# A change to a kernel

A Trainium2 kernel in raw Bass. Each change is traced through the code before it is run; then its result is given, and at the end why.

## The inputs

From the reference program:

~~~python
kernel_name = 'mk_gnn_ffn_d1_gnn_r8_d09e81'
~~~

The reference program's inputs, by name, type and shape:

~~~text
x: float32 [384, 1024]
src: int32 [6144]
dst: int32 [6144]
edge_type_5: int32 [6144]
L0_gnn_edge_type_weights: float32 [4]
L0_gnn_wq: float32 [1024, 1024]
L0_gnn_bq: float32 [1024]
L0_gnn_wk: float32 [1024, 1024]
L0_gnn_bk: float32 [1024]
L0_gnn_wv: float32 [1024, 1024]
L0_gnn_bv: float32 [1024]
L0_gnn_wiq: float32 [1024, 1024]
L0_gnn_biq: float32 [1024]
L0_gnn_wik: float32 [1024, 1024]
L0_gnn_bik: float32 [1024]
L0_gnn_wiv: float32 [1024, 1024]
L0_gnn_biv: float32 [1024]
L0_gnn_wo: float32 [1024, 1024]
L0_gnn_bo: float32 [1024]
L0_ffn_ln_g: float32 [1024]
L0_ffn_ln_b: float32 [1024]
L0_ffn_router_w: float32 [1024, 8]
L0_ffn_eg: float32 [8, 1024]
L0_ffn_eb: float32 [8, 1024]
L0_ffn_W1: float32 [8, 1024, 512]
L0_ffn_b1: float32 [8, 512]
L0_ffn_W2: float32 [8, 1024, 512]
L0_ffn_b2: float32 [8, 512]
L0_ffn_Wo: float32 [8, 512, 1024]
L0_ffn_bo: float32 [8, 1024]
~~~

## The kernel

This version passes the check below. Parts that the changes do not touch are left out, as marked.

~~~python
from contextlib import ExitStack, contextmanager
import numpy as np
import concourse.bass as bass
from concourse import mybir
from concourse.alu_op_type import AluOpType as ALU
F32 = mybir.dt.float32
F32R = mybir.dt.float32r
F16 = mybir.dt.float16
I32 = mybir.dt.int32
U32 = mybir.dt.uint32
ACT = mybir.ActivationFunctionType
AX = mybir.AxisListType.X
P = 128
N = 384
NT = N // P
D = 1024
KT = D // P
HEADS = 16
HD = D // HEADS
EDGES = 6144
EG = EDGES // P
NE = 8
# ... lines 23 to 28 left out
CW = 512
CE = CK * CW
GNN_CHUNKS = 7 * 4
# ... lines 32 to 34 left out
WIN = 2
PIECE = 12
# ... lines 37 to 44 left out
EXPERT_ORDER = expert_order()
CHUNKS = GNN_CHUNKS + len(EXPERT_ORDER)
RAWS = 7
OUT_LAST = GNN_CHUNKS - 1
LNB_FREE = OUT_LAST + 8
XF_FREE = LNB_FREE + 1
# ... lines 51 to 53 left out
FIRST = GNN_CHUNKS + 5
LAST = (NE - 2, NE - 1)
# ... lines 56 to 61 left out
def gnn_ffn(nc, x, src, dst, ety, srcb, dstb, ew, wg, bcols, bo, lng, lnb, lnbc_in, rw, egc, ebc, wf, b1, b2, be, out):
    ctx = ExitStack()
    with ctx:
        def sem(name):
            return ctx.enter_context(nc.semaphore(name))
        def psum(name, shape, dt=F32):
            return ctx.enter_context(nc.psum_tensor(name, shape, dt))
        def sb(stack, name, shape, dt):
            return stack.enter_context(nc.sbuf_tensor(name, shape, dt))
# ... lines 71 to 73 left out
        ident = sb(ctx, "ident", [P, P], F32)
        small = sb(ctx, "small", [P, 70], F32)
        gbias = sb(ctx, "gbias", [P, 6, KT], F32)
        gnn = ExitStack()
        with gnn:
            xt_hi = sb(gnn, "xt_hi", [P, KT, N], F32R)
            xt_lo = sb(gnn, "xt_lo", [P, KT, N], F32R)
            t_hi = sb(gnn, "t_hi", [P, KT, N], F32R)
            t_lo = sb(gnn, "t_lo", [P, KT, N], F32R)
            v_hi = sb(gnn, "v_hi", [P, NT, D], F32R)
            v_lo = sb(gnn, "v_lo", [P, NT, D], F32R)
            mask8 = sb(gnn, "mask8", [P, NT, N], F32)
            with ExitStack() as early:
                xin = sb(early, "xin", [P, NT, D], F32)
                src_i = sb(early, "src_i", [P, 2, PIECE * P], I32)
# ... lines 89 to 106 stand in the diff
            raw5 = sb(ffn, "raw5", [P, CE], F32)
            lngb, lnbb = raw5[:, 0:D], raw5[:, D:2 * D]
            x2sg = sb(ffn, "x2sg", [P, 2 * CW], F32)
            x2c, sg, bob = x2sg[:, 0:CW], x2sg[:, CW:2 * CW], x2sg[:, 0:D]
            with ExitStack() as last:
                yg = sb(last, "yg", [P, 2 * NT, D], F32)
            xg = sb(ffn, "xg", [P, 2, D], F32)
            xg_hi = sb(ffn, "xg_hi", [P, 2, KT, P], F32R)
            xg_lo = sb(ffn, "xg_lo", [P, 2, KT, P], F32R)
            hi.append(sb(ffn, "hi3", [P, CE], F32R))
            lo.append(sb(ffn, "lo3", [P, CE], F32R))
# ... lines 118 to 131 stand in the diff
            hh = sb(ffn, "hh", [P, CW], F32)
            with ExitStack() as router2:
                slot_oh = sb(router2, "slot_oh", [P, NE, NT, P], F16)
            ht_hi = sb(ffn, "ht_hi", [P, 2, HT, P], F32R)
# ... lines 136 to 145 stand in the diff
            slots16 = sb(ffn, "slots16", [P, P], F16)
            tok16 = sb(ffn, "tok16", [P, NT], F16)
            slot_tok = sb(ffn, "slot_tok", [P, NE], U32)
            most = sb(ffn, "most", [P, 1], I32)
            over_cols = sb(ffn, "over_cols", [P, 2, KT], F32)
            lnbc, bw = over_cols[:, 0, :], over_cols[:, 1, :]
            rows_u = sb(ffn, "rows_u", [P, 2, NT], U32)
            xstat = sb(ffn, "xstat", [P, NT, 2, 6], F32)
# ... lines 154 to 160 left out
        B = [ps[:, i, :] for i in range(8)]
        raw_ready = [sem(f"raw_ready{s}") for s in range(RAWS)]
        hi_done, lo_done, chunk_used = sem("hi_done"), sem("lo_done"), sem("chunk_used")
        x_in = [sem(f"x_in{t}") for t in range(NT)]
        edges_in, bias_in, keys_in = sem("edges_in"), sem("bias_in"), [sem("keys_in0"), sem("keys_in1")]
        consts_ready = sem("consts_ready")
        stats_ready, rstd_ready, pool_chain = sem("stats_ready"), sem("rstd_ready"), sem("pool_chain")
        normed, x_turned, x_hi, x_lo = sem("normed"), sem("x_turned"), sem("x_hi"), sem("x_lo")
        dve_chain, act_chain = sem("dve_chain"), sem("act_chain")
        bank_hi, group_evacuated = sem("bank_hi"), sem("group_evacuated")
        types_ready, base_filled, base_ready, base_stored = sem("types_ready"), sem("base_filled"), sem("base_ready"), sem("base_stored")
# ... lines 172 to 178 stand in the diff
        stored = sem("stored")
        ffn_in, rows_in, ffn_consts, rows_ready = sem("ffn_in"), sem("rows_in"), sem("ffn_consts"), sem("rows_ready")
        resid_ready, var_ready, fr_ready, z_ready = sem("resid_ready"), sem("var_ready"), sem("fr_ready"), sem("z_ready")
        xf_turned, xft_ready, logits_ready, z_stored = sem("xf_turned"), sem("xft_ready"), sem("logits_ready"), sem("z_stored")
        gap_ready, gates_ready, sel_ready, pos_ready = sem("gap_ready"), sem("gates_ready"), sem("sel_ready"), sem("pos_ready")
        slot_oh_ready, tok_summed, tok_ready, rows_u_ready = sem("slot_oh_ready"), sem("tok_summed"), sem("tok_ready"), sem("rows_u_ready")
        u_ready, bw_ready, dve_scaled = sem("u_ready"), sem("bw_ready"), sem("dve_scaled")
        gathered, sel_set = [sem("gathered0"), sem("gathered1")], sem("sel_set")
        xg_turned, xg_scaled, xg_hi_done, xg_lo_done = sem("xg_turned"), sem("xg_scaled"), sem("xg_hi_done"), sem("xg_lo_done")
        x2_clipped, silu_done, h_ready, h_turned, ht_hi_done, ht_lo_done = (
            sem("x2_clipped"), sem("silu_done"), sem("h_ready"), sem("h_turned"), sem("ht_hi_done"), sem("ht_lo_done"))
        y_ready, y_stored = sem("y_ready"), [sem("y_stored0"), sem("y_stored1")]
        y_rows_in = [[sem(f"y_rows_in{j}_{t}") for t in range(NT)] for j in range(2)]
        last_oh, last_oh_turned, last_oh_ready = sem("last_oh"), sem("last_oh_turned"), sem("last_oh_ready")
        slot_gates, y_half, y_hi_done, y_lo_done = sem("slot_gates"), sem("y_half"), sem("y_hi_done"), sem("y_lo_done")
        rows_scaled, tile_added, last_summed, out_ready = sem("rows_scaled"), sem("tile_added"), sem("last_summed"), sem("out_ready")
        most_ready, over_raw, over_cols_in = sem("most_ready"), [sem(f"over_raw{s}") for s in range(3)], sem("over_cols_in")
        over_w_hi, over_w_lo, over_expert, over_z_in = sem("over_w_hi"), sem("over_w_lo"), sem("over_expert"), sem("over_z_in")
        over_sel, over_turned, over_hi, over_lo = sem("over_sel"), sem("over_turned"), sem("over_hi"), sem("over_lo")
        over_up, over_clipped, over_silu, over_h = sem("over_up"), sem("over_clipped"), sem("over_silu"), sem("over_h")
        over_scaled, over_h_turned, over_h_hi, over_h_lo, over_down, over_added = (
            sem("over_scaled"), sem("over_h_turned"), sem("over_h_hi"), sem("over_h_lo"), sem("over_down"), sem("over_added"))
        over_dve = sem("over_dve")
# ... lines 202 to 204 left out
            return f0(e) + (2 if e == 0 else 0)
        stat = small[:, 0:36].rearrange("p (t k) -> p t k", t=NT)
# ... lines 207 to 215 stand in the diff
        GATHERS = [(0, 0), (0, 1), (1, 0), (1, 1), (2, 0), (2, 1)]
        YG_SLOT = [0, 2, 4, 1, 3, 5]
        last_rows = raws[RAW[UP_LAST]][:, 0:2 * NT * P].rearrange("p (e t s) -> p e t s", e=2, t=NT)
        last_slots = hi[SLOT[UP_LAST]][:, D:D + 2 * NT * P].rearrange("p (e t s) -> p e t s", e=2, t=NT)
        y_hi = [hi[SLOT[c]][:, 0:D] for c in (UP_LAST, UP_LAST + 1)]
        y_lo = [lo[SLOT[c]][:, 0:D] for c in (UP_LAST, UP_LAST + 1)]
# ... lines 222 to 236 left out
        def crowded(engine, at_end=None):
# ... lines 238 to 246 left out
        def _(sp):
            xv = x.rearrange("(t p) d -> p t d", p=P)
            for t in range(NT):
                sp.dma_start(xin[:, t, :], xv[:, t, :]).then_inc(x_in[t], 16)
            def load(c):
                if raw_before(c) is not None:
                    wait_lo(sp, raw_before(c))
                srcw = wg[c] if c < GNN_CHUNKS else wf[EXPERT_ORDER[c - GNN_CHUNKS][0], EXPERT_ORDER[c - GNN_CHUNKS][1]]
                sp.dma_start(raws[RAW[c]], srcw).then_inc(raw_ready[RAW[c]], 16)
            for c in range(GNN_CHUNKS + 2):
                load(c)
                if c == 3:
                    sp.wait_ge(base_ready, 1)
                    sp.dma_start(mask_rows, mask8[:, :, :]).then_inc(base_stored, 16)
            sp.wait_ge(score_ready, NT * HEADS)
            for t in range(NT):
# ... lines 263 to 271 stand in the diff
            for c in (GNN_CHUNKS + 2, GNN_CHUNKS + 4, GNN_CHUNKS + 5):
                load(c)
            sp.wait_ge(rows_ready, 1)
            load(GNN_CHUNKS + 3)
            for t in range(NT):
                sp.wait_ge(z_ready, t + 1)
# ... lines 278 to 289 stand in the diff
                if c == XF_FREE:
                    sp.wait_ge(sel_set, 1)
                load(c)
            with crowded(sp, at_end=(over_added, NE * (NT - 1))) as e:
                sp.wait_ge(over_expert, e + 1)
                sp.wait_ge(over_sel, e + 1)
                for j in range(EXP_CHUNKS):
                    if j >= 3:
                        sp.wait_ge(over_w_lo, e * EXP_CHUNKS + (j - 2))
                    sp.dma_start(raws[j % 3], wf[bass.ds(e, 1), j].rearrange("o p c -> (o p) c")).then_inc(over_raw[j % 3], 16)
                for j, a in enumerate((egc, ebc)):
                    sp.dma_start(over_cols[:, j, :], a[:, bass.ds(e, 1), :].rearrange("p o k -> p (o k)")).then_inc(over_cols_in, 16)
                for t in range(1, NT):
                    if t > 1:
                        sp.wait_ge(over_turned, e * (NT - 1) + (t - 1))
                    sp.dma_start(xg[:, 1, :], zbuf[t * P:(t + 1) * P, :]).then_inc(over_z_in, 16)
            for n in range(2 * NT):
                rows, cut = slice(n % NT * P, (n % NT + 1) * P), slice(n // NT * CW, (n // NT + 1) * CW)
                sp.wait_ge(out_ready, n + 1)
                sp.dma_start(out[rows, cut], xres[:, n % NT, cut]).then_inc(stored, 16)
            sp.wait_ge(stored, 16 * 2 * NT)
        @block.gpsimd
        def _(pool):
            chain = [0]
            def link(ins):
                chain[0] += 1
                ins.then_inc(pool_chain, 1)
                pool.wait_ge(pool_chain, chain[0])
# ... lines 318 to 322 left out
            pool.affine_select(out=later[:, :], in_=later[:, :], compare_op=ALU.is_gt, fill=0.0, base=0,
                               pattern=[[1, WIN * P]], channel_multiplier=-1).then_inc(consts_ready, 1)
# ... lines 325 to 335 left out
            for g in range(EG):
# ... lines 337 to 339 left out
                pool.indirect_dma_start(out=mbuf[:, :], out_offset=bass.IndirectOffsetOnAxis(ap=bits[:, 1, g:g + 1], axis=0),
                                        in_=colf[:, 5, g:g + 1], in_offset=None).then_inc(scattered, 16)
            pool.wait_ge(scattered, 16 * EG)
            pool.dma_start(mask8[:, :, :], mask_rows).then_inc(mask_in, 16)
# ... lines 344 to 355 left out
            pool.iota(r8[:, 10, :, :], pattern=[[0, NT], [-1, NE]], base=NE, channel_multiplier=0,
                      allow_small_or_imprecise_dtypes=True).then_inc(ffn_consts, 1)
# ... lines 358 to 366 stand in the diff
            add_bias(0)
            pool.wait_ge(o_ready, HEADS)
            pool.memset(brow_f[:, :], 0.0).then_inc(rows_in, 1)
            for t in range(1, NT):
                add_bias(t)
            for t in range(NT):
                pool.wait_ge(var_ready, 2 * t + 1)
                pool.tensor_tensor(fr[:, t, 4:5], fr[:, t, 0:1], halfneg, ALU.pow).then_inc(fr_ready, 1)
                pool.wait_ge(var_ready, 2 * t + 2)
                link(pool.tensor_tensor(fr[:, t, 6:7], fr[:, t, 1:2], halfneg, ALU.pow))
                pool.tensor_tensor(fr[:, t, 5:6], fr[:, t, 3:4], fr[:, t, 6:7], ALU.mult).then_inc(fr_ready, 1)
            def gather_rows(n):
                t, j = GATHERS[n]
                pool.indirect_dma_start(out=yg[:, YG_SLOT[n], :], out_offset=None, in_=ybuf[:, :],
                                        in_offset=bass.IndirectOffsetOnAxis(ap=rows_u[:, j, t:t + 1], axis=0)).then_inc(y_rows_in[j][t], 16)
            def gather_tokens(e, par):
# ... lines 383 to 389 stand in the diff
            pool.wait_ge(tok_ready, 2)
            gather_tokens(1, 1)
# ... lines 392 to 420 left out
        def _(act):
            for j, a in enumerate((src, dst, ety)):
                act.dma_start(cols[:, j, :], a).then_inc(edges_in, 16)
            act.dma_start(gbias[:, :, :], bcols).then_inc(bias_in, 16)
            act.dma_start(ewb[:, 0, :], ew.partition_broadcast(P)).then_inc(bias_in, 16)
# ... lines 426 to 430 left out
            def split_hi(c):
                act.wait_ge(raw_ready[RAW[c]], 16 * raw_loads(c))
                if before(c):
                    act.wait_ge(chunk_used, before(c))
                act.activation(hi[SLOT[c]][:, :], raws[RAW[c]], ACT.Copy).then_inc(hi_done, 1)
            chain = [0]
            def link(ins):
                chain[0] += 1
                ins.then_inc(act_chain, 1)
                act.wait_ge(act_chain, chain[0])
# ... lines 441 to 446 left out
            def evac(i):
# ... lines 448 to 455 left out
                for b in range(4):
                    o = 4 * h + b
                    act.activation(to[:, o, :], banks(group)[b][:, 0:N], ACT.Identity,
                                   bias=gbias[:, m, o:o + 1]).then_inc(bank_hi, 1)
            for i in range(12):
                split_hi(2 * i + 2)
                split_hi(2 * i + 3)
                if i == 0:
                    act.wait_ge(bias_in, 32)
                    link(act.activation(ewb[:, 1, :], ewb[:, 0, :], ACT.Abs))
                    link(act.activation(ewb[:, 1, :], ewb[:, 1, :], ACT.Exp, scale=-1.0))
                    act.activation(ewb[:, 1, :], ewb[:, 1, :], ACT.Ln, bias=1.0).then_inc(types_ready, 1)
                if i < 4:
                    keys(i)
                evac(i)
# ... lines 471 to 493 stand in the diff
                if t:
                    act.wait_ge(logits_ready, t)
# ... lines 496 to 504 stand in the diff
            act.activation(r3[:, 9, :], r3[:, 7, :], ACT.Sigmoid, scale=-1.0).then_inc(gates_ready, 1)
            def scale_tokens(e, par):
                for a in range(2):
                    if e == 0 and a == 1:
                        act.wait_ge(dve_scaled, 1)
                        act.sem_inc(xg_scaled, 1)
                        act.activation(xg_hi[:, par, 4:8, :].rearrange("p k n -> p (k n)"), xg[:, par, CW:D], ACT.Copy).then_inc(xg_hi_done, 1)
# ... lines 512 to 527 left out
            for e in range(NE):
                nxt = [k if FIRST <= k < CHUNKS else None for k in range(f0(e) + 3, f0(e) + 9)]
# ... lines 530 to 547 left out
            act.activation(y_hi[0], y[:, 0, :], ACT.Copy, scale=slot_gate[:, 0:1]).then_inc(y_hi_done, 1)
            act.wait_ge(most_ready, 1)
            for n in (4, 5):
                t, j = GATHERS[n]
                act.wait_ge(y_rows_in[j][t], 16)
                act.activation(yg[:, YG_SLOT[n], :], yg[:, YG_SLOT[n], :], ACT.Copy, scale=r3[:, 8 + j, t:t + 1]).then_inc(rows_scaled, 1)
            for half in range(2):
                act.wait_ge(y_half, half + 1)
                act.wait_ge(chunk_used, UP_LAST + 2)
                act.activation(y_hi[1][:, half * CW:(half + 1) * CW], y[:, 1, half * CW:(half + 1) * CW], ACT.Copy,
                               scale=slot_gate[:, 1:2]).then_inc(y_hi_done, 1)
            with crowded(act) as e:
                act.wait_ge(over_expert, e + 1)
                for j in range(EXP_CHUNKS):
                    act.wait_ge(over_raw[j % 3], e * 32 + 16 * (j // 3 + 1))
                    act.activation(hi[j][:, :], raws[j % 3], ACT.Copy).then_inc(over_w_hi, 1)
# ... lines 564 to 578 left out
        def _(dve):
            chain = [0]
            def link(ins):
                chain[0] += 1
                ins.then_inc(dve_chain, 1)
                dve.wait_ge(dve_chain, chain[0])
            def split_lo(c):
                dve.wait_ge(hi_done, c + 1)
                dve.tensor_tensor(lo[SLOT[c]][:, :], raws[RAW[c]], f32(hi[SLOT[c]][:, :]), ALU.subtract).then_inc(lo_done, 1)
# ... lines 588 to 592 left out
            def x_norm(t):
                dve.wait_ge(rstd_ready, t + 1)
                dve.tensor_scalar(xin[:, t, :], xin[:, t, :], mv[:, t, 0:1], rs[:, 3 + t:4 + t], ALU.subtract, ALU.mult).then_inc(normed, 1)
# ... lines 596 to 653 left out
            def duplicates(q):
# ... lines 655 to 666 left out
                part = slice(q * PIECE, (q + 1) * PIECE)
                link(dve.scalar_tensor_tensor(out=colf[:, 3, part], in0=colf[:, 3, part], scalar=0.0, in1=colf[:, 4, part],
                                              op0=ALU.is_gt, op1=ALU.mult))
                dve.tensor_tensor(bits[:, 1, part], colf[:, 2, part], colf[:, 3, part], ALU.add).then_inc(places_ready, 1)
            for i in range(12):
                split_lo(2 * i + 2)
                split_lo(2 * i + 3)
                if i == 0:
                    edge_columns()
                if 1 <= i < 5:
                    duplicates(i - 1)
# ... lines 678 to 705 stand in the diff
                    dve.scalar_tensor_tensor(out=t_lo[rows, o // 2, :], in0=B[6 + h % 2][rows, 0:N],
                                             scalar=gbias[rows, 1, o // 2:o // 2 + 1], in1=f32(t_hi[rows, o // 2, :]),
                                             op0=ALU.add, op1=ALU.subtract).then_inc(o_lo_done, 1)
                if h == 3:
# ... lines 710 to 722 stand in the diff
                for h in range(2):
                    ins = dve.bn_stats(stat[:, h, :], src[:, h * CW:(h + 1) * CW])
                link(ins)
                link(dve.bn_aggr(to, stat.rearrange("p a b -> p (a b)")))
            def centre(t, h):
                cut = slice(h * CW, (h + 1) * CW)
                dve.scalar_tensor_tensor(out=u[:, cut], in0=xres[:, t, cut], scalar=fmv[:, t, 0:1], in1=lngb[:, cut],
                                         op0=ALU.subtract, op1=ALU.mult).then_inc(u_ready, 1)
# ... lines 731 to 733 left out
            for t in range(NT):
# ... lines 735 to 746 left out
                dve.tensor_tensor(b, a, v, ALU.add).then_inc(var_ready, 1)
# ... lines 748 to 759 left out
                dve.tensor_scalar(fr[:, t, 1:2], fmv[:, t, 3:4], EPS, None, ALU.add).then_inc(var_ready, 1)
                if t == 0:
                    dve.wait_ge(ffn_in, 16 * 10)
                    link(dve.tensor_copy(brow[:, :], brow_f[:, :]))
                    dve.tensor_tensor(brow[32:48, :], brow_f[32:48, :], f32(brow[32:48, :]), ALU.subtract).then_inc(rows_ready, 1)
# ... lines 765 to 795 left out
                    dve.tensor_copy(slot_tok[:, e:e + 1], TOK_BANK[e][:, e:e + 1]).then_inc(tok_ready, 1)
            dve.tensor_reduce(r3[:, 2, 0:1], B[3][:, NT * NE:(NT + 1) * NE], AX, ALU.max)
# ... lines 798 to 805 stand in the diff
                    link(dve.tensor_tensor(tmp[early], oh[early], first_row[early], ALU.mult))
                    link(dve.tensor_reduce(r3[:, 6, :], tmp[early], AX, ALU.add))
# ... lines 808 to 813 stand in the diff
                link(dve.tensor_tensor(tmp, tmp, over_gate, ALU.add))
                link(dve.scalar_tensor_tensor(out=over_gate, in0=pos, scalar=float(CAP), in1=tmp, op0=ALU.is_ge, op1=ALU.mult))
                link(dve.scalar_tensor_tensor(out=gates, in0=pos, scalar=float(CAP), in1=tmp, op0=ALU.is_lt, op1=ALU.mult))
                for j, oh in enumerate((oh1, oh2)):
                    link(dve.tensor_tensor(tmp[early], oh[early], gates[early], ALU.mult))
                    link(dve.tensor_reduce(r3[:, 8 + j, :], tmp[early], AX, ALU.add))
                dve.tensor_copy(most[:, :], r3[:, 2, 0:1]).then_inc(most_ready, 1)
# ... lines 821 to 830 left out
            def store_y(e, par):
                dve.wait_ge(chunk_used, f0(e + 1) + 6 if e < NE - 1 else CHUNKS)
# ... lines 833 to 844 left out
            for e in range(NE):
                nxt = [k if FIRST <= k < CHUNKS else None for k in range(f0(e) + 3, f0(e) + 9)]
# ... lines 847 to 850 left out
                if nxt[0]:
                    split_lo(nxt[0])
                if e == NE - 1:
                    wait_lo(dve, UP_LAST)
                    for j in range(2):
                        for t in range(NT):
                            ins = dve.tensor_scalar(last_rows[:, j, t, :], slots16[:, :], posm[:, t, LAST[j]:LAST[j] + 1], None, ALU.is_equal)
# ... lines 858 to 884 stand in the diff
                link(dve.scalar_tensor_tensor(out=xres[:, t, :], in0=yg[:, YG_SLOT[n], :], scalar=r3[:, 8 + j, t:t + 1],
                                              in1=xres[:, t, :], op0=ALU.mult, op1=ALU.add))
            def y_rest(e, cut):
                dve.scalar_tensor_tensor(out=y_lo[e][:, cut], in0=y[:, e, cut], scalar=slot_gate[:, e:e + 1], in1=f32(y_hi[e][:, cut]),
                                         op0=ALU.mult, op1=ALU.subtract).then_inc(y_lo_done, 1)
# ... lines 890 to 898 left out
            dve.wait_ge(chunk_used, CHUNKS)
# ... lines 900 to 910 left out
                    dve.tensor_tensor(xres[:, t, halves[half]], xres[:, t, halves[half]], B[SUM_BANKS[t][half]],
                                      ALU.add).then_inc(out_ready, 1)
# ... lines 913 to 919 stand in the diff
                    dve.tensor_tensor(lo[j][:, :], raws[j % 3], f32(hi[j][:, :]), ALU.subtract).then_inc(over_w_lo, 1)
                for t in range(1, NT):
# ... lines 922 to 928 left out
                    dve.tensor_tensor(hh[:, :], B[0], sg[:, :], ALU.mult).then_inc(over_dve, 1)
# ... lines 930 to 938 left out
                    dve.scalar_tensor_tensor(out=xres[:, t, :], in0=y[:, 0, :], scalar=fr[:, t, 7:8],
                                             in1=xres[:, t, :], op0=ALU.mult, op1=ALU.add).then_inc(over_added, 1)
                    dve.wait_ge(over_added, step)
        @block.tensor
        def _(pe):
# ... lines 944 to 950 left out
            def keep_busy(times):
                for _ in range(times):
                    pe.matmul(B[1][:, 0:P], ident[:, :], ident[:, :], start=True, stop=True)
# ... lines 954 to 963 left out
            def half(i):
# ... lines 965 to 968 left out
                for part in range(2):
                    c = 2 * i + part
                    wait_lo(pe, c)
                    if i == 0:
                        pe.wait_ge(x_lo, NT * (part + 1))
                    if NAMES[m][1] == "2":
                        pe.wait_ge(group_evacuated, 2 * (m - 1) + part + 1)
# ... lines 976 to 988 left out
            def scores(h):
                rows = slice(HD * (h % 2), HD * (h % 2) + HD)
                for i in range(NT):
                    if h > 0:
                        pe.wait_ge(score_max, 3 * (h - 1) + i + 1)
                    tok = slice(i * P, (i + 1) * P)
# ... lines 995 to 1007 stand in the diff
                    pe.wait_ge(o_lo_done, h - 1)
                pair = slice((h // 2) * P, (h // 2 + 1) * P)
                for j in range(NT):
                    pe.wait_ge(at_lo_done, 3 * h + j + 1)
                    ins = three(B[6 + h % 2][:, 0:N], (v_hi[:, j, pair], v_lo[:, j, pair]),
                                (at_hi[:, h % 2, j, :], at_lo[:, h % 2, j, :]), j == 0, j == NT - 1)
                ins.then_inc(o_ready, 1)
            for i in range(12):
                half(i)
            pe.wait_ge(group_evacuated, 11)
            keep_warm(B[0], WARM_UP)
# ... lines 1019 to 1031 stand in the diff
                for k in range(KT):
                    if k % 4 == 0:
                        pe.wait_ge(u_ready, 2 * t + k // 4 + 1)
                        if t:
                            pe.wait_ge(xft_ready, 2 * (t - 1) + k // 4 + 1)
                    ins = pe.transpose(B[6 + k // 4][:, (k % 4) * P:(k % 4 + 1) * P], u[:, k * P:(k + 1) * P], ident[:, :])
# ... lines 1038 to 1045 left out
            for t in range(NT):
                tok = slice(t * P, (t + 1) * P)
                for h in range(2):
                    for k in range(KT):
# ... lines 1050 to 1055 left out
                        ins = three(B[2 * t + h], (t_hi[:, k, tok], t_lo[:, k, tok]), weight(24 + 2 * h + k // CK, k % CK),
                                    k == 0, k == KT - 1)
                        if t == NT - 1 and (h, k) in ((0, CK), (1, 0), (1, CK - 1)):
                            ins.then_inc(chunk_used, 1)
                    ins.then_inc(proj_ready, 1)
# ... lines 1061 to 1069 stand in the diff
                for j in range(t + 1):
                    ins = pe.matmul(B[3][:, t * NE:(t + 1) * NE], ones16[:, :] if j < t else later16[:, :], sel16[:, j, :],
                                    start=j == 0, stop=j == t)
            for j in range(NT):
                ins = pe.matmul(B[3][:, NT * NE:(NT + 1) * NE], ones16[:, :], sel16[:, j, :], start=j == 0, stop=j == NT - 1)
            ins.then_inc(pos_ready, 1)
            for e in range(NE):
                pe.wait_ge(slot_oh_ready, e + 1)
# ... lines 1078 to 1086 stand in the diff
                    pe.wait_ge(xg_scaled, 2 * e)
                for k in range(KT):
                    ins = pe.transpose(B[5 + k // 4][:, (k % 4) * P:(k % 4 + 1) * P], xg[:, par, k * P:(k + 1) * P], ident[:, :])
# ... lines 1090 to 1096 stand in the diff
                    for kk in range(CK):
                        k = CK * part + kk
                        ins = three(bank, (xg_hi[:, par, k, :], xg_lo[:, par, k, :]), weight(c + part, kk), False, k == KT - 1)
                    ins.then_inc(chunk_used, 1)
            def down(e, par, c):
                pe.wait_ge(ht_lo_done, e + 1)
                if e:
# ... lines 1104 to 1110 stand in the diff
                        ins = three(B[3 + part], (ht_hi[:, par, k, :], ht_lo[:, par, k, :]), weight(c + part, k), False, k == HT - 1)
                    ins.then_inc(chunk_used, 1)
            def turn_hidden(e):
# ... lines 1114 to 1121 left out
            for e in range(NE):
                par = e % 2
                c = up_chunks(e)
                pe.wait_ge(sel_set, e + 1)
# ... lines 1126 to 1146 left out
            def add_last(j, halves, first):
                for half in halves:
                    if j == 1:
                        pe.wait_ge(y_lo_done, 2 + half)
                    for t in range(NT):
                        for part in (y_hi, y_lo):
                            ins = pe.matmul(B[SUM_BANKS[t][half]], last_slots[:, j, t, :], part[j][:, half * CW:(half + 1) * CW],
                                            start=first and part is y_hi, stop=not first and part is y_lo)
                        if not first:
                            ins.then_inc(last_summed, 1)
            pe.wait_ge(last_oh_ready, 2)
            pe.wait_ge(slot_gates, 1)
            pe.wait_ge(y_lo_done, 1)
# ... lines 1160 to 1166 stand in the diff
                return ins
            pe.wait_ge(out_ready, 2 * NT)
            pe.sem_inc(over_expert, 1)
            with crowded(pe) as e:
                pe.wait_ge(over_sel, e + 1)
                pe.wait_ge(over_w_lo, e * EXP_CHUNKS + EXP_CHUNKS)
                for t in range(1, NT):
# ... lines 1174 to 1182 left out
                    over_sum(B[0], xg_hi, xg_lo, KT, 2, slice(0, CW)).then_inc(over_up, 1)
# ... lines 1184 to 1189 left out
                    over_sum(B[4], ht_hi, ht_lo, HT, 5, slice(D + CW, 2 * D)).then_inc(over_down, 1)
# ... lines 1191 to 1225 left out
~~~

## The check

Each version is built for the chip and then run in the instruction-level simulator with its race detector on. The run must end, and the outputs must be finite and agree with the reference within bounds. A version can fail by a data race, a semaphore race, a deadlock, NaN or inf, wrong values, a read of memory that it has not written, or a refusal by the build. The simulator fills memory that was never written with NaN and refuses most reads of bytes that still belong to an earlier tile. The race detector takes semaphore waits and drains, with what follows from them, as order. Queue order serves between TensorE's matmuls and transposes, except in the row-tile case below; on another engine it does not order a compute instruction's write after an earlier compute instruction's read, whatever the distance. It also counts as data races, when nothing orders them, two engines on one PSUM bank and 32-partition quadrant, reads included; two matmuls from different row tiles of one tiling mode into one bank and quadrant; and two Pool instructions in which different Q7 cores both read or both write the same 16 partitions, the cores being counted from each operand's start partition. A wait on an engine's compute instruction covers its earlier compute instructions. Most reads of SBUF or PSUM bytes last written under another tensor's name are refused, padding included.

## Change 1, to the kernel above

~~~diff
--- before.py
+++ after.py
@@ -89,18 +89,18 @@
                 dst_i = sb(early, "dst_i", [P, 2, PIECE * P], I32)
                 keyb = sb(early, "keyb", [P, PIECE * P], F32)
                 eqt = sb(early, "eqt", [P, 2, WIN * P], F32)
+                wterm = sb(early, "wterm", [P, 4, EG], F32)
+                dump = sb(early, "dump", [P, EG], F32)
+                later = sb(early, "later", [P, WIN * P], F32)
+                cols = sb(early, "cols", [P, 3, EG], I32)
+                colf = sb(early, "colf", [P, 6, EG], F32)
+                bits = sb(early, "bits", [P, 2, EG], I32)
+                ewb = sb(early, "ewb", [P, 4, 4], F32)
             k_hi = sb(gnn, "k_hi", [P, KT, N], F32R)
             k_lo = sb(gnn, "k_lo", [P, KT, N], F32R)
-            pr = sb(gnn, "pr", [P, 2, NT, N], F32)
+            pr = sb(gnn, "pr", [P, 3, NT, N], F32)
             at_hi = sb(gnn, "at_hi", [P, 2, NT, N], F32R)
             at_lo = sb(gnn, "at_lo", [P, 2, NT, N], F32R)
-            cols = sb(gnn, "cols", [P, 3, EG], I32)
-            colf = sb(gnn, "colf", [P, 6, EG], F32)
-            wterm = sb(gnn, "wterm", [P, 4, EG], F32)
-            bits = sb(gnn, "bits", [P, 2, EG], I32)
-            dump = sb(gnn, "dump", [P, EG], F32)
-            later = sb(gnn, "later", [P, WIN * P], F32)
-            ewb = sb(gnn, "ewb", [P, 4, 4], F32)
         q_hi, q_lo = xt_hi, xt_lo
         with ExitStack() as ffn:
             xres = sb(ffn, "xres", [P, NT, D], F32)
@@ -118,14 +118,14 @@
             with ExitStack() as over:
                 over_wo_hi, over_wo_lo = sb(over, "over_wo_hi", [P, CE], F32R), sb(over, "over_wo_lo", [P, CE], F32R)
             raws = [raw[:, j, :] for j in range(3)] + [sb(ffn, f"raw{s}", [P, CE], F32)[:, :] for s in (3, 4)]
-            brow_f = raws[4][0:48, :]
+            brow_f = raws[4]
             hi += [sb(ffn, "hi4", [P, CE], F32R), over_wo_hi]
             lo += [sb(ffn, "lo4", [P, CE], F32R), over_wo_lo]
             with ExitStack() as experts:
                 y = sb(experts, "y", [P, 2, D], F32)
             xfb = sb(ffn, "xfb", [P, NT + 1, D], F32)
             xf, u = xfb[:, 0:NT, :], xfb[:, NT, :]
-            brow = sb(ffn, "brow", [48, 2 * D], F32R)
+            brow = sb(ffn, "brow", [P, 2 * D], F32R)
             with ExitStack() as router:
                 xft = sb(router, "xft", [P, KT, P], F32)
             raws += [raw5[:, :], xfb[:, NT - 1:NT + 1, :].rearrange("p a d -> p (a d)")]
@@ -136,10 +136,10 @@
             ht_lo = sb(ffn, "ht_lo", [P, 2, HT, P], F32R)
             rws = sb(ffn, "rws", [P, KT, NE], F32)
             egb = sb(ffn, "egb", [P, 2, NE, KT], F32)
-            sels = sb(ffn, "sels", [48, NE], F32)
-            selx = sb(ffn, "selx", [48, 3, P], F32R)
+            selx = sb(ffn, "selx", [P, 3, P], F32R)
             r8 = sb(ffn, "r8", [P, 12, NT, NE], F32)
             r3 = sb(ffn, "r3", [P, 10, NT], F32)
+            sels = sb(ffn, "sels", [P, NE], F32)
             sel16 = sb(ffn, "sel16", [P, NT, NE], F16)
             ones16 = sb(ffn, "ones16", [P, P], F16)
             later16 = sb(ffn, "later16", [P, P], F16)
@@ -172,7 +172,7 @@
         places_ready, scattered, mask_in = sem("places_ready"), sem("scattered"), sem("mask_in")
         score_ready, score_max, exp_done, normalised = (
             sem("score_ready"), sem("score_max"), sem("exp_done"), sem("normalised"))
-        first_inverse, first_normalised = sem("first_inverse"), sem("first_normalised")
+        inverse_ready = sem("inverse_ready")
         p_turned, at_hi_done, at_lo_done = sem("p_turned"), sem("at_hi_done"), sem("at_lo_done")
         o_ready, o_hi_done, o_lo_done = sem("o_ready"), sem("o_hi_done"), sem("o_lo_done")
         proj_ready, resid_in = sem("proj_ready"), sem("resid_in")
@@ -207,9 +207,9 @@
         mv = small[:, 36:42].rearrange("p (t k) -> p t k", t=NT)
         rs = small[:, 42:48]
         halfneg = small[:, 48:49]
-        negmax = small[:, 52:58].rearrange("p (b i) -> p b i", b=2)
-        rsum = small[:, 58:64].rearrange("p (b i) -> p b i", b=2)
-        rinv = small[:, 64:70].rearrange("p (b i) -> p b i", b=2)
+        negmax = small[:, 52:61].rearrange("p (b i) -> p b i", b=3)
+        rsum = small[:, 61:70].rearrange("p (b i) -> p b i", b=3)
+        rinv = small[:, 0:9].rearrange("p (b i) -> p b i", b=3)
         SCALE8 = 1.0 / 8.0
         HALVES = [(m, h) for m in range(6) for h in range(2)]
         NAMES = ["v1", "v2", "k1", "k2", "q1", "q2"]
@@ -263,9 +263,9 @@
                 sp.dma_start(xres[:, t, :], xv[:, t, :]).then_inc(resid_in, 16)
             for a, b in ((bob, bo), (lngb, lng), (lnbb, lnb)):
                 sp.dma_start(a, b.partition_broadcast(P)).then_inc(resid_in, 16)
+            sp.wait_ge(rows_in, 1)
             for a, b in ((rws[:, :, :], rw), (lnbc, lnbc_in), (egb[:, 0, :, :], egc), (egb[:, 1, :, :], ebc)):
                 sp.dma_start(a, b).then_inc(ffn_in, 16)
-            sp.wait_ge(rows_in, 1)
             for r in (0, 32):
                 for a, cut in ((b1, slice(0, CW)), (b2, slice(CW, 2 * CW)), (be, slice(D, 2 * D))):
                     sp.dma_start(brow_f[r:r + NE, cut], a).then_inc(ffn_in, 16)
@@ -278,12 +278,14 @@
                 sp.dma_start(zbuf[t * P:(t + 1) * P, :], xf[:, t, :]).then_inc(z_stored, 16)
                 if t == 1:
                     load(GNN_CHUNKS + 6)
+                    sp.wait_ge(var_ready, 2 * NT)
+                    load(LNB_FREE)
             sp.wait_ge(gathered[0], 16)
             def y_store(e, par):
                 sp.wait_ge(y_ready, e + 1)
                 sp.dma_start(ybuf[e * CAP:(e + 1) * CAP, :], y[:, par, :]).then_inc(y_stored[par], 16)
             stores = 0
-            for c in range(LNB_FREE, CHUNKS):
+            for c in range(XF_FREE, CHUNKS):
                 if stores < LAST[0] and c == min(f0(stores + 2) + 8, CHUNKS - 1):
                     y_store(stores, stores % 2)
                     stores += 1
@@ -358,9 +360,11 @@
             pool.iota(r8[:, 11, :, :], pattern=[[0, NT], [CAP, NE]], base=0, channel_multiplier=0,
                       allow_small_or_imprecise_dtypes=True).then_inc(ffn_consts, 1)
             for h in range(HEADS):
-                pool.wait_ge(first_inverse, h + 1)
-                pool.tensor_scalar(pr[:, h % 2, 0, :], pr[:, h % 2, 0, :], rinv[:, h % 2, 0:1], None,
-                                   ALU.mult).then_inc(first_normalised, 1)
+                for i in range(NT):
+                    if i < 2:
+                        pool.wait_ge(inverse_ready, 2 * h + i + 1)
+                    pool.tensor_scalar(pr[:, h % 3, i, :], pr[:, h % 3, i, :], rinv[:, h % 3, i:i + 1], None,
+                                       ALU.mult).then_inc(normalised, 1)
             def add_bias(t):
                 pool.tensor_tensor(xres[:, t, :], xres[:, t, :], bob, ALU.add).then_inc(resid_ready, 1)
             pool.wait_ge(resid_in, 16 * 6)
@@ -383,7 +387,7 @@
                 pool.indirect_dma_start(out=xg[:, par, :], out_offset=None, in_=zbuf[:, :],
                                         in_offset=bass.IndirectOffsetOnAxis(ap=slot_tok[:, e:e + 1], axis=0)).then_inc(gathered[par], 16)
             def select(e, slot):
-                pool.tensor_copy(selx[:, slot, :], sels[:, e:e + 1].to_broadcast([48, P])).then_inc(sel_set, 1)
+                pool.tensor_copy(selx[:, slot, :], sels[:, e:e + 1].to_broadcast([P, P])).then_inc(sel_set, 1)
             pool.wait_ge(z_stored, 16 * NT)
             pool.wait_ge(tok_ready, 1)
             gather_tokens(0, 0)
@@ -471,23 +475,24 @@
             def exps(h):
                 for i in range(NT):
                     act.wait_ge(score_max, NT * h + i + 1)
-                    act.activation(pr[:, h % 2, i, :], pr[:, h % 2, i, :], ACT.Exp, scale=-1.0,
-                                   bias=negmax[:, h % 2, i:i + 1], accum_out=rsum[:, h % 2, i:i + 1]).then_inc(exp_done, 1)
+                    act.activation(pr[:, h % 3, i, :], pr[:, h % 3, i, :], ACT.Exp, scale=-1.0,
+                                   bias=negmax[:, h % 3, i:i + 1], accum_out=rsum[:, h % 3, i:i + 1]).then_inc(exp_done, 1)
             exps(0)
-            for h in range(HEADS + 2):
-                if h >= 2:
-                    o, rows = h - 2, slice(HD * (h % 2), HD * (h % 2) + HD)
-                    act.wait_ge(o_ready, o + 1)
-                    act.activation(t_hi[rows, o // 2, :], B[6 + h % 2][rows, 0:N], ACT.Identity,
-                                   bias=gbias[rows, 1, o // 2:o // 2 + 1]).then_inc(o_hi_done, 1)
+            exps(1)
+            for h in range(HEADS + 1):
                 if h == 3:
                     split_hi(OUT_LAST - 1)
                 if h < HEADS:
                     for j in range(NT):
                         act.wait_ge(p_turned, NT * h + j + 1)
                         act.activation(at_hi[:, h % 2, j, :], B[3 + j][:, 0:N], ACT.Copy).then_inc(at_hi_done, 1)
-                if h + 1 < HEADS:
-                    exps(h + 1)
+                if h + 2 < HEADS:
+                    exps(h + 2)
+                if h >= 1:
+                    o, rows = h - 1, slice(HD * ((h - 1) % 2), HD * ((h - 1) % 2) + HD)
+                    act.wait_ge(o_ready, o + 1)
+                    act.activation(t_hi[rows, o // 2, :], B[6 + o % 2][rows, 0:N], ACT.Identity,
+                                   bias=gbias[rows, 1, o // 2:o // 2 + 1]).then_inc(o_hi_done, 1)
             split_hi(OUT_LAST)
             split_hi(GNN_CHUNKS)
             for t in range(NT):
@@ -496,9 +501,11 @@
                 for a in range(2):
                     act.wait_ge(xf_turned, 2 * t + a + 1)
                     act.activation(xft[:, 4 * a:4 * a + 4, :].rearrange("p k n -> p (k n)"), B[6 + a], ACT.Copy).then_inc(xft_ready, 1)
+                if t == NT - 1:
+                    split_hi(32)
                 act.wait_ge(fr_ready, 2 * t + 2)
                 act.activation(xf[:, t, :], xf[:, t, :], ACT.Identity, scale=fr[:, t, 6:7], bias=fr[:, t, 5:6]).then_inc(z_ready, 1)
-                for c in ((29, 30), (31, 32), ())[t]:
+                for c in ((29, 30), (31,), ())[t]:
                     split_hi(c)
             act.wait_ge(gap_ready, 1)
             act.activation(r3[:, 8, :], r3[:, 7, :], ACT.Sigmoid)
@@ -678,28 +685,26 @@
                 evac(i)
             dve.wait_ge(mask_in, 16)
             def maxima(h):
-                if h >= 2:
-                    dve.wait_ge(p_turned, NT * (h - 1))
+                if h >= 3:
+                    dve.wait_ge(p_turned, NT * (h - 2))
                 for i in range(NT):
                     dve.wait_ge(score_ready, NT * h + i + 1)
-                    dve.tensor_tensor_reduce(out=pr[:, h % 2, i, :], in0=B[i][:, 0:N], in1=mask8[:, i, :],
+                    dve.tensor_tensor_reduce(out=pr[:, h % 3, i, :], in0=B[i][:, 0:N], in1=mask8[:, i, :],
                                              scale=-SCALE8, scalar=BIG, op0=ALU.add, op1=ALU.min,
-                                             accum_out=negmax[:, h % 2, i:i + 1]).then_inc(score_max, 1)
-            def normalise(h):
-                dve.wait_ge(exp_done, NT * (h + 1))
-                link(dve.reciprocal(rinv[:, h % 2, 1:NT], rsum[:, h % 2, 1:NT]))
-                for i in range(1, NT):
-                    dve.tensor_scalar(pr[:, h % 2, i, :], pr[:, h % 2, i, :], rinv[:, h % 2, i:i + 1], None,
-                                      ALU.mult).then_inc(normalised, 1)
-            def inverse(h):
-                dve.wait_ge(exp_done, NT * h + 1)
-                dve.reciprocal(rinv[:, h % 2, 0:1], rsum[:, h % 2, 0:1]).then_inc(first_inverse, 1)
+                                             accum_out=negmax[:, h % 3, i:i + 1]).then_inc(score_max, 1)
+            def inverse(h, tiles, done):
+                dve.wait_ge(exp_done, NT * h + done)
+                dve.reciprocal(rinv[:, h % 3, tiles], rsum[:, h % 3, tiles]).then_inc(inverse_ready, 1)
+            FIRST_TILE, OTHERS = (slice(0, 1), 1), (slice(1, NT), NT)
             maxima(0)
-            inverse(0)
-            normalise(0)
+            inverse(0, *FIRST_TILE)
+            maxima(1)
+            inverse(0, *OTHERS)
+            inverse(1, *FIRST_TILE)
+            inverse(1, *OTHERS)
             for h in range(HEADS + 2):
-                if h + 1 < HEADS:
-                    maxima(h + 1)
+                if h + 2 < HEADS:
+                    maxima(h + 2)
                 if h >= 2:
                     o, rows = h - 2, slice(HD * (h % 2), HD * (h % 2) + HD)
                     dve.wait_ge(o_hi_done, o + 1)
@@ -710,13 +715,13 @@
                     split_lo(OUT_LAST - 1)
                 if h < HEADS:
                     for j in range(NT):
-                        if j == NT - 1 and h + 1 < HEADS:
-                            inverse(h + 1)
+                        if j == NT - 1 and h + 2 < HEADS:
+                            inverse(h + 2, *FIRST_TILE)
                         dve.wait_ge(at_hi_done, NT * h + j + 1)
                         dve.tensor_tensor(at_lo[:, h % 2, j, :], B[3 + j][:, 0:N], f32(at_hi[:, h % 2, j, :]),
                                           ALU.subtract).then_inc(at_lo_done, 1)
-                if h + 1 < HEADS:
-                    normalise(h + 1)
+                if h + 2 < HEADS:
+                    inverse(h + 2, *OTHERS)
             split_lo(OUT_LAST)
             split_lo(GNN_CHUNKS)
             def both_stats(src, stat, to):
@@ -798,8 +803,8 @@
             dve.wait_ge(tok_summed, NE)
             dve.tensor_copy(slot_tok[:, 2:NE], B[7][:, 2:NE]).then_inc(tok_ready, 1)
             split_lo(FIRST - 3)
-            def gate_columns():
-                early = (slice(None), slice(None), slice(0, LAST[0]))
+            early = (slice(None), slice(None), slice(0, LAST[0]))
+            def row_columns():
                 for j, oh in enumerate((oh1, oh2)):
                     link(dve.tensor_tensor(tmp[early], oh[early], pos[early], ALU.mult))
                     link(dve.tensor_reduce(r3[:, 5, :], tmp[early], AX, ALU.add))
@@ -808,6 +813,7 @@
                     link(dve.scalar_tensor_tensor(out=r3[:, 3 + j, :], in0=r3[:, 5, :], scalar=float(CAP - 1),
                                                   in1=r3[:, 6, :], op0=ALU.min, op1=ALU.add))
                 dve.tensor_copy(rows_u[:, :, :], r3[:, 3:5, :]).then_inc(rows_u_ready, 1)
+            def gate_columns():
                 dve.wait_ge(gates_ready, 1)
                 link(dve.tensor_tensor(over_gate, oh1, wide(r3[:, 8, :]), ALU.mult))
                 link(dve.tensor_tensor(tmp, oh2, wide(r3[:, 9, :]), ALU.mult))
@@ -858,27 +864,27 @@
                     ins.then_inc(last_oh, 1)
                 if nxt[1]:
                     split_lo(nxt[1])
+                if e == 0:
+                    row_columns()
                 dve.wait_ge(chunk_used, up_chunks(e) + 2)
                 if e:
                     dve.wait_ge(h_ready, e)
                 dve.tensor_scalar(x2c[:, :], B[1], 20.0, -20.0, ALU.min, ALU.max).then_inc(x2_clipped, 1)
+                if e == 0:
+                    gate_columns()
                 if nxt[2]:
                     split_lo(nxt[2])
                 if e + 1 < NE:
                     tokens_lo(e + 1, (e + 1) % 2)
-                if nxt[3]:
-                    split_lo(nxt[3])
                 dve.wait_ge(silu_done, e + 1)
                 dve.wait_ge(chunk_used, up_chunks(e) + 4)
                 if e:
                     dve.wait_ge(h_turned, e)
                 link(dve.tensor_tensor(hh[:, :], B[0], sg[:, :], ALU.mult))
                 dve.tensor_scalar(hh[:, :], hh[:, :], 10000.0, -10000.0, ALU.min, ALU.max).then_inc(h_ready, 1)
-                for k in nxt[4:6]:
+                for k in nxt[3:6]:
                     if k:
                         split_lo(k)
-                if e == 0:
-                    gate_columns()
             def add_rows(n):
                 t, j = GATHERS[n]
                 dve.wait_ge(y_rows_in[j][t], 16)
@@ -913,7 +919,7 @@
             dve.wait_ge(out_ready, 2 * NT)
             with crowded(dve) as e:
                 dve.tensor_copy(fr[:, :, 7:8], over_gate[:, :, bass.ds(e, 1)])
-                dve.tensor_copy(selx[:, 0, :], sels[:, bass.ds(e, 1)].to_broadcast([48, P])).then_inc(over_sel, 1)
+                dve.tensor_copy(selx[:, 0, :], sels[:, bass.ds(e, 1)].to_broadcast([P, P])).then_inc(over_sel, 1)
                 dve.wait_ge(over_sel, e + 1)
                 for j in range(EXP_CHUNKS):
                     dve.wait_ge(over_w_hi, e * EXP_CHUNKS + (j + 1))
@@ -995,13 +1001,12 @@
                     three(B[i][:, 0:N], (q_hi[rows, h // 2, tok], q_lo[rows, h // 2, tok]),
                           (k_hi[rows, h // 2, :], k_lo[rows, h // 2, :]), True, True).then_inc(score_ready, 1)
             def turn(h):
-                pe.wait_ge(first_normalised, h + 1)
-                pe.wait_ge(normalised, (NT - 1) * (h + 1))
+                pe.wait_ge(normalised, NT * (h + 1))
                 for j in range(NT):
                     if h > 0:
                         pe.wait_ge(at_lo_done, 3 * (h - 1) + j + 1)
                     for i in range(NT):
-                        ins = pe.transpose(B[3 + j][:, i * P:(i + 1) * P], pr[:, h % 2, i, j * P:(j + 1) * P], ident[:, :])
+                        ins = pe.transpose(B[3 + j][:, i * P:(i + 1) * P], pr[:, h % 3, i, j * P:(j + 1) * P], ident[:, :])
                     ins.then_inc(p_turned, 1)
             def attend(h):
                 if h >= 2:
@@ -1019,13 +1024,14 @@
             pe.wait_ge(group_evacuated, 12)
             scores(0)
             scores(1)
+            scores(2)
             for h in range(HEADS + 1):
                 if h < HEADS:
                     turn(h)
                 if h >= 1:
                     attend(h - 1)
-                if h + 2 < HEADS:
-                    scores(h + 2)
+                if h + 3 < HEADS:
+                    scores(h + 3)
             def router(t):
                 if t == 0:
                     pe.wait_ge(ffn_in, 16 * 10)
@@ -1061,9 +1067,8 @@
             for k in range(KT):
                 ins = pe.matmul(B[2][:, NE:2 * NE], lnbc[:, k:k + 1].to_broadcast([P, P]), rws[:, k, :], start=k == 0, stop=k == KT - 1)
             ins.then_inc(bw_ready, 1)
-            keep_busy(4)
             router(NT - 1)
-            keep_busy(12)
+            keep_busy(6)
             pe.wait_ge(sel_ready, 1)
             pe.wait_ge(ffn_consts, 6)
             for t in range(NT):
@@ -1078,9 +1083,6 @@
                 for t in range(NT):
                     ins = pe.matmul(TOK_BANK[e][:, e:e + 1], slot_oh[:, e, t, :], tok16[:, t:t + 1], start=t == 0, stop=t == NT - 1)
                 ins.then_inc(tok_summed, 1)
-                if e:
-                    keep_busy(2)
-            keep_busy(12)
             def turn_tokens(e, par):
                 pe.wait_ge(gathered[par], 16 * (e // 2 + 1))
                 if e:
@@ -1090,7 +1092,7 @@
                     if k % 4 == 3:
                         ins.then_inc(xg_turned, 1)
             def up(bank, e, par, c, cols):
-                pe.matmul(bank, selx[0:40, e % 3, :], brow[0:40, cols], start=True, stop=False)
+                pe.matmul(bank, selx[:, e % 3, :], brow[:, cols], start=True, stop=False)
                 for part in range(2):
                     wait_lo(pe, c + part)
                     pe.wait_ge(xg_lo_done, 2 * e + part + 1)
@@ -1104,7 +1106,7 @@
                     pe.wait_ge(y_ready, e)
                 for part in range(2):
                     cols = slice(D + part * CW, D + (part + 1) * CW)
-                    pe.matmul(B[3 + part], selx[0:40, e % 3, :], brow[0:40, cols], start=True, stop=False)
+                    pe.matmul(B[3 + part], selx[:, e % 3, :], brow[:, cols], start=True, stop=False)
                 for part in range(2):
                     wait_lo(pe, c + part)
                     for k in range(HT):
@@ -1160,7 +1162,7 @@
             add_last(0, (0, 1), True)
             add_last(1, (0, 1), False)
             def over_sum(bank, act_hi, act_lo, tiles, chunk0, bias_cols):
-                pe.matmul(bank, selx[0:40, 0, :], brow[0:40, bias_cols], start=True, stop=False)
+                pe.matmul(bank, selx[:, 0, :], brow[:, bias_cols], start=True, stop=False)
                 for k in range(tiles):
                     s, w = chunk0 + k // CK, slice(k % CK * CW, (k % CK + 1) * CW)
                     ins = three(bank, (act_hi[:, 0, k, :], act_lo[:, 0, k, :]), (hi[s][:, w], lo[s][:, w]), False, k == tiles - 1)
~~~

### Trace

Step 1, the hunks in order.
- Seven edge tensors move from gnn into early. pr gets three head slots.
- brow_f, brow, selx and sels grow from 48 to 128 partitions. sels moves behind r3.
- first_inverse and first_normalised give way to inverse_ready. negmax, rsum and rinv get three slots each, with rinv at small[:, 0:9].
- SP: the rws/lnbc/egb loads follow `rows_in`. load(LNB_FREE) moves to t == 1, behind var_ready.
- Pool normalises all three tiles. select broadcasts over 128 rows.
- ACT: exps run two heads ahead, evacuation lags by one head, split_hi(32) is later.
- DVE: maxima and inverses run two heads ahead, gate_columns is split, nxt[3] is later.
- PE: turn waits on normalised alone, scores run three ahead, keep_busy calls shrink, bias matmuls use 128 rows.

Step 2, early overlay. Bytes are counted from the gnn start. Four xt/t tensors make 49152, v 24576, mask8 4608, so early starts at 78336. Relative to that, xin, src_i, dst_i, keyb and eqt end at 45056. Then wterm ends at 45824, dump 46016, later 47040, cols 47616, colf 48768, bits 49152, ewb 49216. Afterwards k_hi and k_lo end at 24576, pr 38400, at_hi 47616, at_lo 56832. Can at_hi or at_lo overwrite live edge data? The scatters read bits and colf, Pool waits `scattered, 16 * EG`, then loads mask8. DVE waits `mask_in` before maxima(0). The first at_hi write waits p_turned, which follows normalised, inverse_ready and all earlier DVE work. pr lies over dst_i and keyb and is written by DVE after the same wait. Use of these names by left-out lines after that point cannot be seen.

Step 3, ffn overlay. gnn ends at 78336 + 56832 = 135168, before it 134720. ffn, with CK = HT = 4: xres to 12288, raw5 20480, x2sg 24576, xg group 49152, hi3/lo3 65536, raw3/raw4 81920, hi4/lo4 98304, xfb 114688, brow 122880, hh 124928, ht 133120, rws 133376, egb 133888, selx 135424, r8 136576, r3 136696, then sels. Pool fills r8 before the heads, and 135424 exceeds 135168. sels also clears it. rws and egb now sit under at_lo; their DMAs wait `rows_in`, whose memset follows `o_ready, HEADS`, so every attend has finished reading. selx is under at_lo's tail but is set only after z_stored. No added peak comes from gnn, because ffn ends higher.

Step 4, brow_f. The memset now covers 128 rows of 73728 to 81920, which is mask8 and part of k_hi. maxima and scores are finished by o_ready 16. `tensor_copy(brow, brow_f)` then fills rows 48 to 127 with zeros, so those bias rows are finite. sels must be filled on 128 rows; its fill is left out, and a `[:, :]` form would follow the new shape.

Step 5, small. stat is 0:36 and rinv 0:9. DVE's bn_aggr that reads stat is followed by x_norm's wait for rstd_ready, which Pool raises behind stats_ready, and the first reciprocal comes much later. No overlap remains.

Step 6, inverse_ready. DVE order is inv(0,first)=1, inv(0,others)=2, inv(1)=3 and 4, then each h+2. Pool for h=0 waits 1 and 2, for h=5 waits 11 and 12, for h=15 waits 31 and 32. Does the count prove the exp? The value 2h+1 follows exp_done 3h+1, and 2h+2 follows 3h+3, which covers tiles 1 and 2. DVE is the only incrementer.

Step 7, slot reuse. maxima(3) waits p_turned 3, head 0 turned; maxima(15) waits 39, heads to 12. That proves pr, negmax and, through normalised, rinv of the old head are read. exps(3) rewrites rsum slot 0 after score_max from maxima(3), which DVE issues after inverse(0); a wait on an engine's compute instruction covers its earlier compute instructions. inverse(3,first) comes in DVE trip 1 after at_hi_done 5, so Pool's head 0 is done.

Step 8, deadlock in the pipeline. Start: scores(1) needs maxima(0); scores(2) needs maxima(1), which follows exp_done 1. Trip 0: maxima(2) has scores(2). At j=2 DVE waits exp_done 7, ACT runs exps(2) after at_hi(0,2), and turn(0) needs no at_lo. Trip 1: scores(3) stands at the end of PE trip 0; turn(1) j=2 needs at_lo_done 3, given; exps(3) follows. ACT then waits o_ready 1, from attend(0) after turn(1). Trip 2: o_hi_done 1 is there. attend(2) waits o_lo_done 1, from DVE trip 2. Last: ACT h=16 evacuates o=15 and DVE trip 17 reads it. All advance.

Step 9, PSUM. ACT reads B[6 + o % 2] after o_ready, DVE reads it after o_hi_done, attend(o+2) waits o_lo_done o+1. In B[3+j], at_lo follows at_hi, and the next transpose waits at_lo_done. at_hi slot 0 for head 2 waits p_turned 7, after attend(0) on PE. Scores banks wait score_max. No two engines share a bank with nothing to order them.

Step 10, load(35) into raw5. lngb and lnbb must be finished. SP waits `var_ready, 2 * NT`; the sixth increment is the DVE op adding EPS to tile 2's second variance. The statistics of the normalised row need both scale and bias applied; those lines are left out, and nothing printed reads lngb later. DVE needs nothing SP issues afterwards, since ffn_in was issued earlier. The main loop starts at 36, so 35 is loaded once.

Step 11, split_hi(32) stays in chunk order (31, then 32). It precedes fr_ready at t=2 and needs raw 32, loaded before 31. Where DVE makes lo 31 and 32 is left out.

Step 12, nxt[3]. store_y waiting f0(e+1)+6, and up_chunks(0) = f0(0)+2 = 28, give f0(e) = 26+6e: expert 1 has up 32..35, then down(0) 36 and 37. nxt for e=1 is 35..40, so nxt[3] = 38 belongs to up(2). h_ready(1) needs chunk_used 36 and h_turned 1; lo 35, 36, 37 are already issued. At e=7 nxt[3] = 74 is down(7). No printed wait needs it sooner.

Step 13, columns. row_columns uses tmp and r3 rows 3 to 6 with links. gate_columns waits gates_ready, raised by ACT before any tokens. rows_u's unlinked copy reads rows 3:5, which gates does not write. `early` is defined before both functions.

Step 14, bias matmuls: selx[:, e % 3, :] and brow are both 128 rows, legal and of one row tiling with their successors. The removed keep_busy calls carried no waits.

Step 15, weighing. No fault follows from printed lines. The riskiest new accesses are rws/egb under at_lo, closed by `sp.wait_ge(rows_in, 1)`, and load(35), closed by the var_ready wait. The residue is the unseen sels fill and the unseen DVE tile loop. The forecast is a pass.

Verdict before the run: it passes the check (chance of passing: 82 in 100).

### Result

The version passed the check. It also gave the right result on a Trainium2 chip.

## Why change 1 passed

A near version failed with a data race:

~~~text
RaceCondition: Single-core race (core 0)
WRITE(rws) without proper synchronization with prior op WRITE(at_lo) which is DVE instruction #347, but this WRITE is only synchronized with DVE instructions through #332. The current op is SDMA packets on HWDGE queue of SP (qSPDynamicHW) engines 0,1,2,3,4,5,6,7,8,9,10,11,12,13,14,15 (#40 on engine 0).
Prior Instruction I-2177 : DVE TensorTensor wait:S[at_hi_done]>=41 out=[dt.float32r@at_lo_set+1536:[[2304, 128], [1, 384]]] in=[dt.float32@ps_set+2048:[[4096, 128], [1, 384]], dt.float32@at_hi_set+1536:[[2304, 128], [1, 384]]] op=AluOpType.subtract  update:S[at_lo_done]++1
[cut]
~~~

From that version to this one:

~~~diff
--- before.py
+++ after.py
@@ -93,4 +93,8 @@
                 dump = sb(early, "dump", [P, EG], F32)
                 later = sb(early, "later", [P, WIN * P], F32)
+                cols = sb(early, "cols", [P, 3, EG], I32)
+                colf = sb(early, "colf", [P, 6, EG], F32)
+                bits = sb(early, "bits", [P, 2, EG], I32)
+                ewb = sb(early, "ewb", [P, 4, 4], F32)
             k_hi = sb(gnn, "k_hi", [P, KT, N], F32R)
             k_lo = sb(gnn, "k_lo", [P, KT, N], F32R)
@@ -98,8 +102,4 @@
             at_hi = sb(gnn, "at_hi", [P, 2, NT, N], F32R)
             at_lo = sb(gnn, "at_lo", [P, 2, NT, N], F32R)
-            cols = sb(gnn, "cols", [P, 3, EG], I32)
-            colf = sb(gnn, "colf", [P, 6, EG], F32)
-            bits = sb(gnn, "bits", [P, 2, EG], I32)
-            ewb = sb(gnn, "ewb", [P, 4, 4], F32)
         q_hi, q_lo = xt_hi, xt_lo
         with ExitStack() as ffn:
@@ -137,8 +137,8 @@
             rws = sb(ffn, "rws", [P, KT, NE], F32)
             egb = sb(ffn, "egb", [P, 2, NE, KT], F32)
-            sels = sb(ffn, "sels", [P, NE], F32)
             selx = sb(ffn, "selx", [P, 3, P], F32R)
             r8 = sb(ffn, "r8", [P, 12, NT, NE], F32)
             r3 = sb(ffn, "r3", [P, 10, NT], F32)
+            sels = sb(ffn, "sels", [P, NE], F32)
             sel16 = sb(ffn, "sel16", [P, NT, NE], F16)
             ones16 = sb(ffn, "ones16", [P, P], F16)
@@ -264,7 +264,7 @@
             for a, b in ((bob, bo), (lngb, lng), (lnbb, lnb)):
                 sp.dma_start(a, b.partition_broadcast(P)).then_inc(resid_in, 16)
+            sp.wait_ge(rows_in, 1)
             for a, b in ((rws[:, :, :], rw), (lnbc, lnbc_in), (egb[:, 0, :, :], egc), (egb[:, 1, :, :], ebc)):
                 sp.dma_start(a, b).then_inc(ffn_in, 16)
-            sp.wait_ge(rows_in, 1)
             for r in (0, 32):
                 for a, cut in ((b1, slice(0, CW)), (b2, slice(CW, 2 * CW)), (be, slice(D, 2 * D))):
~~~

The riskiest place is `rws`, which `sp` loads by DMA near the end of attention. With `pr` at three slots, `at_lo` lies at bytes 125952 to 135168 from the start of gnn, and `rws` at 133120 to 133376. With two slots, `at_lo` ended at 130560, below it.

In the near version the `rws` load came before `sp.wait_ge(rows_in, 1)`, so the last fresh compute wait in front of it was `sp.wait_ge(score_ready, NT * HEADS)`. That wait proves PE's work only through `scores(15)`. PE issues it at the end of trip 12, before `turn(13)`. The message names the DVE subtraction waiting for `at_hi_done` 41, which is head 13, tile 1. It writes slot 1, tile 1 of `at_lo`, bytes 132096 to 133632, which cover `rws`. The load was ordered only behind DVE #332, the write is #347.

Here the load follows `sp.wait_ge(rows_in, 1)`. Pool raises `rows_in` after `pool.wait_ge(o_ready, HEADS)`, and `attend` waits for `at_lo_done` of its head, so every write and read of `at_lo` is over. `egb` lies there too and loads behind the same wait. The rule that a DMA's write needs a wait behind another engine's earlier access to the same bytes comes from the check and the message; the overlap comes from the code.

The trace in hindsight. The forecast was right. Step 3 decided it: it placed `rws` and `egb` under `at_lo` and closed this with `rows_in` behind `o_ready, HEADS`, the very line the near version's load lacked. The pass settles step 4's doubt about the unseen `sels` fill on 128 rows, as well as the unseen DVE work of steps 10 and 11, as far as the check goes. Step 2 left open late uses of the edge tensors in unprinted lines; step 12 inferred f0(e) = 26 + 6e without the definition, which agrees with `store_y` (38 for e = 0). Step 10's placing of chunk 35 in `raw5` rests on the unprinted `RAW`.

To carry over. When a buffer in an overlaid region grows, recompute which later tensors now lie under its neighbours, and check that each DMA into them waits for the last reader and writer of the old bytes, not just for an earlier stage such as the scores.
